# A change to a kernel

A Trainium2 kernel in Tile for eight cores. Each change is traced through the code before it is run; then its result is given, and at the end why.

## The inputs

From the reference program:

~~~python
kernel_name = 'mk_prb_d1_jaxref_r8_18aa20'
~~~

The reference program's inputs, by name, type and shape, before any split over the cores:

~~~text
L0_attn_x: bfloat16 [2, 1024, 256]
L0_attn_wq_down: bfloat16 [256, 192]
L0_attn_wq_nope: bfloat16 [192, 2048]
L0_attn_wq_rope: bfloat16 [192, 1024]
L0_attn_wkv_down: bfloat16 [256, 64]
L0_attn_wv_up: bfloat16 [64, 3072]
L0_attn_wk_nope: bfloat16 [64, 2048]
L0_attn_wk_rope: bfloat16 [64, 1024]
L0_attn_wo: bfloat16 [3072, 256]
L0_ffn_gate_w: bfloat16 [32, 256]
L0_ffn_w_gate_proj: bfloat16 [32, 96, 256]
L0_ffn_w_up_proj: bfloat16 [32, 96, 256]
L0_ffn_w_down_proj: bfloat16 [32, 256, 96]
~~~

## The kernel

This version passes the check below.

~~~python
import numpy as np
import ml_dtypes
import concourse.bass as bass
import concourse.tile as tile
from concourse import mybir
from concourse.kernels.custom_comms.mesh import tile_mesh_allgather_device, tile_mesh_alltoall_device
BF = mybir.dt.bfloat16
F32 = mybir.dt.float32
ACT = mybir.ActivationFunctionType
ALU = mybir.AluOpType
AX = mybir.AxisListType
ET = mybir.EngineType
G4 = ("core_b", "hbm")
CORES = [list(range(8))]
def input_shard_spec():
    return {
        "L0_attn_x": ("core_a", None, None),
        "L0_attn_wq_nope": (None, G4),
        "L0_attn_wq_rope": (None, G4),
        "L0_attn_wv_up": (None, G4),
        "L0_attn_wk_nope": (None, G4),
        "L0_attn_wk_rope": (None, G4),
        "L0_attn_wo": (G4, None),
        "L0_ffn_w_gate_proj": (G4, None, None),
        "L0_ffn_w_up_proj": (G4, None, None),
        "L0_ffn_w_down_proj": (G4, None, None),
    }
def _tables():
    inv = 1.0 / 10000.0 ** (np.arange(0, 64, 2, dtype=np.float32) / np.float32(64))
    fr = np.outer(np.arange(1024, dtype=np.float32), inv).astype(np.float32)
    c = np.cos(fr).T
    s = np.sin(fr).T
    cos = np.concatenate([c, c, c, c], 0)
    sin = np.concatenate([-s, s, -s, s], 0)
    return cos.astype(ml_dtypes.bfloat16), sin.astype(ml_dtypes.bfloat16)
def _consts():
    k = np.zeros((128, 160), np.float32)
    k[:, 0:128] = np.eye(128)
    for r in range(8):
        for p in range(16):
            k[r * 16 + p, 128 + (r // 4) * 16 + p] = 1.0
    return k.astype(ml_dtypes.bfloat16)
def kernel(tc, ins, outs):
    nc = tc.nc
    out = outs[0]
    x = ins["L0_attn_x"]
    SCALE = 1.0 / 192.0**0.5
    RLO, RHI = 1e-30, 1e25
    cos_np, sin_np = _tables()
    cos_d = nc.inline_tensor(cos_np, name="ropecos")
    sin_d = nc.inline_tensor(sin_np, name="ropesin")
    k_d = nc.inline_tensor(_consts(), name="kconsts")
    with (
        tc.tile_pool(name="cst", bufs=1) as cp,
        tc.tile_pool(name="wrk", bufs=3) as wp,
        tc.tile_pool(name="pss", bufs=2, space=bass.MemoryType.PSUM) as psS,
        tc.tile_pool(name="psa", bufs=2, space=bass.MemoryType.PSUM) as psA,
        tc.tile_pool(name="psb", bufs=2, space=bass.MemoryType.PSUM) as psB,
        nc.allow_non_contiguous_dma(reason="weight layouts"),
    ):
        def big():
            return psS.tile([128, 1024], F32, name="s")
        def pa(dt=F32):
            return psA.tile([128, 512 if dt == F32 else 1024], dt, name="a")
        def pb(dt=F32):
            return psB.tile([128, 512 if dt == F32 else 1024], dt, name="b")
        xs = cp.tile([128, 8, 256], BF, name="xs")
        xv = x[0].rearrange("(j p) c -> p j c", p=128)
        nc.sync.dma_start(out=xs[:, 0:4, :], in_=xv[:, 0:4, :])
        nc.sync.dma_start(out=xs[:, 4:8, :], in_=xv[:, 4:8, :])
        kc = cp.tile([128, 160], BF, name="kc")
        nc.scalar.dma_start(out=kc[:], in_=k_d[:, :])
        ident = kc[:, 0:128]
        sel = kc[:, 128:160]
        wqd = cp.tile([128, 2, 192], BF, name="wqd")
        nc.scalar.dma_start(out=wqd[:], in_=ins["L0_attn_wq_down"].rearrange("(h c) r -> c h r", c=128))
        wkn = cp.tile([64, 512], BF, name="wkn")
        nc.sync.dma_start(out=wkn[:], in_=ins["L0_attn_wk_nope"][:, :])
        wqn = cp.tile([96, 2, 512], BF, name="wqn")
        nc.scalar.dma_start(out=wqn[:], in_=ins["L0_attn_wq_nope"].rearrange("(h r) n -> r h n", r=96))
        gw = cp.tile([32, 256], BF, name="gw")
        nc.scalar.dma_start(out=gw[:], in_=ins["L0_ffn_gate_w"][:, :])
        wg = cp.tile([128, 6, 256], BF, name="wg")
        wu = cp.tile([128, 6, 256], BF, name="wu")
        nc.sync.dma_start(out=wg[:], in_=ins["L0_ffn_w_gate_proj"].rearrange("e i c -> (e i) c").rearrange("(p k) c -> p k c", k=6))
        wqr = cp.tile([96, 2, 256], BF, name="wqr")
        nc.sync.dma_start(out=wqr[:], in_=ins["L0_attn_wq_rope"].rearrange("(h r) n -> r h n", r=96))
        wkvd = cp.tile([128, 2, 2, 64], BF, name="wkvd")
        nc.sync.dma_start(out=wkvd[:, :, 0, :], in_=ins["L0_attn_wkv_down"].rearrange("(h c) r -> c h r", c=128))
        wkr = cp.tile([128, 256], BF, name="wkr")
        for lo in (0, 64):
            nc.gpsimd.dma_start(out=wkr[lo:lo + 64, :], in_=ins["L0_attn_wk_rope"][:, :])
        nc.sync.dma_start(out=wu[:], in_=ins["L0_ffn_w_up_proj"].rearrange("e i c -> (e i) c").rearrange("(p k) c -> p k c", k=6))
        cosT = cp.tile([128, 1024], BF, name="cosT")
        sinT = cp.tile([128, 1024], BF, name="sinT")
        nc.sync.dma_start(out=cosT[:], in_=cos_d[:, :])
        nc.sync.dma_start(out=sinT[:], in_=sin_d[:, :])
        wd = cp.tile([128, 2, 8, 96], BF, name="wd")
        for hh in range(2):
            nc.sync.dma_start(out=wd[:, hh, :, :], in_=ins["L0_ffn_w_down_proj"][:, hh * 128:(hh + 1) * 128, :].rearrange("e c i -> c e i"))
        wvu = cp.tile([64, 768], BF, name="wvu")
        nc.gpsimd.dma_start(out=wvu[:], in_=ins["L0_attn_wv_up"][:, :])
        wo = cp.tile([96, 8, 256], BF, name="wo")
        nc.sync.dma_start(out=wo[:], in_=ins["L0_attn_wo"].rearrange("(n d) c -> d n c", d=96))
        mhalf = cp.tile([128, 8], F32, name="mhalf")
        nc.gpsimd.memset(mhalf[:], -0.5)
        va = cp.tile([128, 8, 65], BF, name="va")
        nc.gpsimd.memset(va[:, :, 64:65], 1.0)
        pid = nc.vector.partition_id()
        loc0 = nc.vector.snap((pid % 4) * 8)
        st = cp.tile([128, 8, 6], F32, name="st")
        mv = cp.tile([128, 8, 2], F32, name="mv")
        rstd = cp.tile([128, 8], F32, name="rstd")
        nbias = cp.tile([128, 8], F32, name="nbias")
        xn = cp.tile([128, 8, 256], BF, name="xn")
        xnT = cp.tile([128, 2, 1024], BF, name="xnT")
        wqdT = cp.tile([96, 2, 256], BF, name="wqdT")
        gwT = cp.tile([128, 2, 32], BF, name="gwT")
        wknT = cp.tile([128, 4, 64], BF, name="wknT")
        chT = cp.tile([128, 4, 256], BF, name="chT")
        bq = cp.tile([128, 2, 2, 2, 64], BF, name="bq")
        wqrP = cp.tile([128, 2, 256], BF, name="wqrP")
        wkrP = cp.tile([128, 4, 2, 32], BF, name="wkrP")
        wgT = cp.tile([128, 2, 6, 2, 128], BF, name="wgT")
        wgTf = wgT[:].rearrange("p a b k e -> p (a b k) e")
        wdT = cp.tile([128, 6, 256], BF, name="wdT")
        wvT = cp.tile([96, 2, 4, 64], BF, name="wvT")
        wvo = cp.tile([128, 2, 256], BF, name="wvo")
        latT = cp.tile([128, 1024], BF, name="latT")
        KT = cp.tile([128, 4, 1024], BF, name="KT")
        QT = cp.tile([128, 4, 1024], BF, name="QT")
        hT = cp.tile([128, 6, 1024], BF, name="hT")
        wexp = cp.tile([128, 1024], BF, name="wexp")
        vcopy = lambda o, i: nc.vector.tensor_copy(out=o, in_=i)
        acopy = lambda o, i: nc.scalar.copy(o, i)
        with tc.manual_schedule(engines={ET.PE, ET.Activation, ET.Pool, ET.DVE}):
            def bn(j):
                nc.vector.bn_stats(out=st[:, j, :], in_=xs[:, j, :])
            def ag(j):
                nc.vector.bn_aggr(out=mv[:, j, :], in_=st[:, j, :])
            def rs_(hf):
                sl = slice(4 * hf, 4 * hf + 4)
                nc.vector.tensor_scalar(rstd[:, sl], mv[:, sl, 1], 1e-5, None, ALU.add)
                nc.gpsimd.tensor_tensor(out=rstd[:, sl], in0=rstd[:, sl], in1=mhalf[:, sl], op=ALU.pow)
            def xn_(hf):
                for j in range(4 * hf, 4 * hf + 4):
                    nc.vector.tensor_scalar(xn[:, j, :], xs[:, j, :], mv[:, j, 0:1], rstd[:, j:j + 1], ALU.subtract, ALU.mult)
            def xtrans(hf, ev):
                pt = pa(BF)
                for ch in range(2):
                    for jj in range(4):
                        nc.tensor.transpose(pt[:, ch * 512 + jj * 128: ch * 512 + (jj + 1) * 128], xn[:, 4 * hf + jj, ch * 128:(ch + 1) * 128], ident)
                ev(xnT[:, :, hf * 512:(hf + 1) * 512], pt[:].rearrange("p (a b) -> p a b", a=2))
            blocks = [(w, ch, k) for w in range(2) for k in range(6) for ch in range(2)]
            def wtrans(n0, ev):
                pt = pb(BF)
                for n in range(8):
                    w, ch, k = blocks[n0 + n]
                    nc.tensor.transpose(pt[:, n * 128:(n + 1) * 128], (wg, wu)[w][:, k, ch * 128:(ch + 1) * 128], ident)
                ev(wgTf[:, n0:n0 + 8, :], pt[:].rearrange("p (a b) -> p a b", a=8))
            def wdtrans(k0, nk, ev):
                pt = pb(BF)
                for k in range(nk):
                    for hh in range(2):
                        nc.tensor.transpose(pt[:, k * 256 + hh * 128:k * 256 + (hh + 1) * 128], wd[:, hh, :, :].rearrange("p e (i k) -> p (e i) k", k=6)[:, :, k0 + k], ident)
                ev(wdT[:, k0:k0 + nk, :], pt[:, 0:nk * 256].rearrange("p (a b) -> p a b", a=nk))
            junk = cp.tile([128, 512], BF, name="junk")
            nc.vector.memset(junk[:], 0.0)
            pj = big()
            for i in range(9):
                nc.tensor.matmul(pj[:, 0:512], junk[:, 0:128], junk[:], start=True, stop=True)
            bn(0)
            for j in range(1, 8):
                bn(j)
                ag(j - 1)
                if j == 4:
                    rs_(0)
            ag(7)
            rs_(1)
            xn_(0)
            xn_(1)
            nc.gpsimd.tensor_copy(out=wkvd[:, :, 1, :], in_=wkvd[:, :, 0, :])
            for j in range(2):
                wv_ = wkr[:].rearrange("p (h f j) -> p h f j", h=4, j=2)[:, :, :, j]
                nc.gpsimd.tensor_copy(out=wkrP[:, :, j, :], in_=wv_)
            ptw = pb(BF)
            for ch in range(2):
                for q in range(2):
                    nc.tensor.transpose(ptw[0:96, (q * 2 + ch) * 128:(q * 2 + ch + 1) * 128], wqd[:, ch, q * 96:(q + 1) * 96], ident)
            acopy(wqdT[:].rearrange("p a b -> p (a b)"), ptw[0:96, 0:512])
            ptn = pa(BF)
            for h in range(4):
                nc.tensor.transpose(ptn[:, h * 64: (h + 1) * 64], wkn[:, h * 128:(h + 1) * 128], ident[0:64, 0:64])
            acopy(wknT[:].rearrange("p a b -> p (a b)"), ptn[:, 0:256])
            for i in range(4):
                nc.tensor.matmul(pj[:, 0:512], junk[:, 0:128], junk[:], start=True, stop=True)
            pc = big()
            for h in range(4):
                for q in range(2):
                    nc.tensor.matmul(pc[:, h * 256:(h + 1) * 256], wqn[:, q, h * 128:(h + 1) * 128], wqdT[:, q, :], start=q == 0, stop=q == 1)
            acopy(chT[:], pc[:].rearrange("p (a b) -> p a b", a=4))
            w0 = []
            wtrans(0, lambda o, i: w0.append((o, i)))
            ptg = psS.tile([128, 2048], BF, name="s")
            for ch in range(2):
                nc.tensor.transpose(ptg[:, ch * 32: ch * 32 + 32], gw[:, ch * 128:(ch + 1) * 128], ident[0:32, 0:32])
            vcopy(gwT[:].rearrange("p a b -> p (a b)"), ptg[:, 0:64])
            xtrans(0, acopy)
            pr = pb()
            for ch in range(2):
                for q in range(2):
                    nc.tensor.matmul(pr[:, ch * 256:(ch + 1) * 256], wqdT[:, q, ch * 128:(ch + 1) * 128], wqr[:, q, :], start=q == 0, stop=q == 1)
            xtrans(1, vcopy)
            for j in range(2):
                acopy(wqrP[:].rearrange("p a (h j f) -> p (a h) j f", h=4, j=2)[:, :, j, :],
                      pr[:].rearrange("p (ah f j) -> p ah f j", ah=8, j=2)[:, :, :, j])
            acopy(*w0[0])
        with tc.manual_schedule(engines={ET.SP}):
            pb_ = pa()
            for h in range(4):
                for ch in range(2):
                    o = ch * 256 + (h // 2) * 128 + (1 - h % 2) * 64
                    nc.tensor.matmul(pb_[:, o:o + 64], chT[:, h, ch * 128:(ch + 1) * 128], wknT[:, h, :], start=True, stop=True)
            def unit(u):
                J, k = 1 - u // 6, u % 6
                js = slice(J * 512, (J + 1) * 512)
                pg = pa()
                pu = pb()
                for ch in range(2):
                    nc.tensor.matmul(pg[:], wgT[:, 0, k, ch, :], xnT[:, ch, js], start=ch == 0, stop=ch == 1)
                for ch in range(2):
                    nc.tensor.matmul(pu[:], wgT[:, 1, k, ch, :], xnT[:, ch, js], start=ch == 0, stop=ch == 1)
                th = wp.tile([128, 512], F32, name="th", bufs=3)
                sg = wp.tile([128, 512], BF, name="sg", bufs=3)
                uw = wp.tile([128, 512], BF, name="uw", bufs=8)
                nc.scalar.activation(th[:], pg[:], ACT.Tanh, scale=0.5)
                nc.vector.scalar_tensor_tensor(out=sg[:], in0=th[:], scalar=1.0, in1=pg[:], op0=ALU.add, op1=ALU.mult)
                nc.vector.tensor_tensor(out=uw[:], in0=pu[:], in1=sg[:], op=ALU.mult)
                (nc.vector if u > 9 or u < 1 or u % 2 else nc.gpsimd).tensor_tensor(out=hT[:, k, js], in0=uw[:], in1=wexp[:, js], op=ALU.mult)
            ropes = {}
            def rope_start(which, pair, t2eng=None):
                pp = big()
                for J in range(2):
                    o = pp[:, J * 512:(J + 1) * 512]
                    if which == "k":
                        nc.tensor.matmul(o, wkrP[J * 64:J * 64 + 64, 2 * pair:2 * pair + 2, :, :].rearrange("p a b c -> p (a b c)"), latT[J * 64:J * 64 + 64, J * 512:(J + 1) * 512], start=True, stop=True)
                    else:
                        for ch in range(2):
                            nc.tensor.matmul(o, wqrP[:, ch, pair * 128:(pair + 1) * 128], xnT[:, ch, J * 512:(J + 1) * 512], start=ch == 0, stop=ch == 1)
                raw = wp.tile([128, 1024], BF, name="raw")
                acopy(raw[:], pp[:])
                sw = wp.tile([128, 1024], BF, name="sw")
                for a in range(4):
                    b = a ^ 1
                    (nc.gpsimd if a > 1 and which == "q" and pair == 0 else nc.sync).dma_start(out=sw[b * 32:(b + 1) * 32, :], in_=raw[a * 32:(a + 1) * 32, :])
                t2 = wp.tile([128, 1024], BF, name="t2")
                ropes[which, pair] = (raw, sw, t2)
            def rope_t2(which, pair, eng):
                raw, sw, t2 = ropes[which, pair]
                eng.tensor_tensor(out=t2[:], in0=sw[:], in1=sinT[:], op=ALU.mult)
            def rope_mul(which, pair, eng=None):
                raw, sw, t2 = ropes[which, pair]
                t1 = wp.tile([128, 1024], BF, name="t1", bufs=4)
                (eng or nc.gpsimd).tensor_tensor(out=t1[:], in0=raw[:], in1=cosT[:], op=ALU.mult)
                ropes[which, pair] = (t1, sw, t2)
            def rope_end(which, pair):
                dst = KT if which == "k" else QT
                t1, sw, t2 = ropes[which, pair]
                for q in range(2):
                    s = slice(q * 64, (q + 1) * 64)
                    nc.vector.tensor_tensor(out=dst[s, 2 * pair + q, :], in0=t1[s, :], in1=t2[s, :], op=ALU.add)
            def qabs(pair):
                pp = big()
                for J in range(2):
                    for ch in range(2):
                        nc.tensor.matmul(pp[:, J * 512:(J + 1) * 512], bq[:, ch, pair, :, :].rearrange("p a b -> p (a b)"), xnT[:, ch, J * 512:(J + 1) * 512], start=ch == 0, stop=ch == 1)
                acopy(QT[64:128, 2 * pair, :], pp[64:128, :])
                (vcopy if pair else acopy)(QT[0:64, 2 * pair + 1, :], pp[0:64, :])
            rope_start("q", 0)
            pk = big()
            pl = pa()
            for J in range(2):
                for ch in range(2):
                    nc.tensor.matmul(pk[:, J * 512:(J + 1) * 512], wkvd[:, ch, :, :].rearrange("p a b -> p (a b)"), xnT[:, ch, J * 512:(J + 1) * 512], start=ch == 0, stop=ch == 1)
            for j in range(8):
                for ch in range(2):
                    nc.tensor.matmul(pl[:, j * 32:(j + 1) * 32], xnT[:, ch, j * 128:(j + 1) * 128], gwT[:, ch, :], start=ch == 0, stop=ch == 1)
            lg = cp.tile([128, 8, 32], F32, name="lg")
            vcopy(lg[:].rearrange("p a b -> p (a b)"), pl[:, 0:256])
            acopy(latT[:], pk[:])
            acopy(bq[:].rearrange("p a b c d -> p (a b c d)"), pb_[:])
            rope_start("k", 0)
            for lo in (0, 64):
                hh = KT[lo:lo + 64, :, :].rearrange("p (a b) t -> p a b t", b=2)[:, :, 1 - lo // 64, :]
                nc.gpsimd.dma_start(out=hh, in_=latT[lo:lo + 64, :].unsqueeze(1).broadcast_to([64, 2, 1024]))
            top = cp.tile([128, 8, 8], F32, name="top")
            for j in range(8):
                nc.vector.max(out=top[:, j, :], in_=lg[:, j, :])
            lgl = cp.tile([128, 8, 8], F32, name="lgl")
            vcopy(lgl[:], lg[:, :, bass.ds(loc0, 8)])
            dt_ = cp.tile([128, 8, 16], F32, name="dt_")
            mx = top[:, :, 0:1].broadcast_to([128, 8, 8])
            nc.vector.tensor_tensor(out=dt_[:, :, 0:8], in0=top[:], in1=mx, op=ALU.subtract)
            nc.vector.tensor_tensor(out=dt_[:, :, 8:16], in0=lgl[:], in1=mx, op=ALU.subtract)
            ex = cp.tile([128, 8, 16], F32, name="ex")
            nc.scalar.activation(ex[:], dt_[:], ACT.Exp)
            rope_mul("q", 0)
            rope_mul("k", 0)
            qabs(0)
            msk = cp.tile([128, 8, 8], F32, name="msk")
            nc.vector.tensor_tensor(out=msk[:], in0=lgl[:], in1=top[:, :, 7:8].broadcast_to([128, 8, 8]), op=ALU.is_ge)
            sm = cp.tile([128, 8], F32, name="sm")
            nc.vector.tensor_reduce(out=sm[:], in_=ex[:, :, 0:8], axis=AX.X, op=ALU.add)
            nc.vector.tensor_tensor(out=msk[:], in0=msk[:], in1=ex[:, :, 8:16], op=ALU.mult)
            nc.vector.reciprocal(out=sm[:], in_=sm[:])
            nc.vector.scalar_tensor_tensor(out=msk[:], in0=msk[:], scalar=0.5, in1=sm[:].unsqueeze(2).broadcast_to([128, 8, 8]), op0=ALU.mult, op1=ALU.mult)
            wrep = cp.tile([128, 64, 16], BF, name="wrep")
            vcopy(wrep[:], msk[:].rearrange("p a b -> p (a b)").unsqueeze(2).broadcast_to([128, 64, 16]))
            wtrans(8, acopy)
            wtrans(16, acopy)
            rope_t2("q", 0, nc.vector)
            rope_end("q", 0)
            rope_t2("k", 0, nc.vector)
            rope_end("k", 0)
            pv = pa(BF)
            for i in range(8):
                nc.tensor.transpose(pv[:, i * 64:(i + 1) * 64], latT[0:64, i * 128:(i + 1) * 128], ident[0:64, 0:64])
            acopy(va[:, :, 0:64], pv[:, 0:512].rearrange("p (a b) -> p a b", a=8))
            pt = pa(BF)
            for j in range(8):
                nc.tensor.transpose(pt[:, j * 128:(j + 1) * 128], wrep[:, j * 8:(j + 1) * 8, :].rearrange("p a b -> p (a b)"), ident)
            vcopy(wexp[:], pt[:])
            groups = {
                "B": [[(0, 0), (1, 256), (2, 512), (3, 768)]],
                "J": [[(0, 0), (1, 512)], [(2, 0), (3, 512)], [(4, 0), (5, 512), (7, 896)], [(6, 0)]],
            }
            T0 = {"A": 0, "B": 256, "J": 512}
            TN = {"A": 2, "B": 2, "J": 4}
            loc = {}
            pcs = {}
            ctxn = {}
            cT = {}
            po = {}
            part = {}
            rsall = cp.tile([128, 32], F32, name="rsall")
            rscol = {"J": 0, "B": 16, "A": 24}
            def mask(P, off):
                nc.gpsimd.affine_select(out=P[:, off:off + 128], in_=P[:, off:off + 128], pattern=[[1, 128]], compare_op=ALU.is_ge, fill=0.0, base=0, channel_multiplier=-1)
            def smm(ps, blk, h, i, off):
                t0 = max(T0[blk], 128 * i)
                w = T0[blk] + 128 * TN[blk] - t0
                nc.tensor.matmul(ps[:, off:off + w], KT[:, h, i * 128:(i + 1) * 128], QT[:, h, t0:t0 + w], start=True, stop=True)
                return t0, off + w
            def scores(blk, h, g):
                ps = big()
                P = wp.tile([128, 1024], BF, name="P", bufs=12)
                tot = 0
                for i, off in groups[blk][g]:
                    t0, e = smm(ps, blk, h, i, off)
                    loc[blk, h, i] = (P, off, t0)
                    tot = max(tot, e)
                nc.scalar.activation(P[:, 0:tot], ps[:, 0:tot], ACT.Exp, scale=SCALE)
                for i, off in groups[blk][g]:
                    if 128 * i >= T0[blk]:
                        mask(P, off)
            def scoresA(pair):
                ps = big()
                P = wp.tile([128, 1024], BF, name="P", bufs=12)
                for q in range(2):
                    for i, off in ((0, q * 512), (1, q * 512 + 256)):
                        t0, e = smm(ps, "A", 2 * pair + q, i, off)
                        loc["A", 2 * pair + q, i] = (P, off, t0)
                nc.scalar.activation(P[:].rearrange("p (q s) -> p q s", q=2)[:, :, 0:384], ps[:].rearrange("p (q s) -> p q s", q=2)[:, :, 0:384], ACT.Exp, scale=SCALE)
                for q in range(2):
                    mask(P, q * 512)
                    mask(P, q * 512 + 256)
            def pvmm(blk, h, jjs):
                if (blk, h) not in pcs:
                    pcs[blk, h] = pa()
                pc = pcs[blk, h]
                for jj in jjs:
                    j = T0[blk] // 128 + jj
                    for i in range(j + 1):
                        P, off, t0 = loc[blk, h, i]
                        o = off + 128 * j - t0
                        nc.tensor.matmul(pc[:, jj * 65:jj * 65 + 65], P[:, o:o + 128], va[:, i, :], start=i == 0, stop=i == j)
            def norm(blk, h):
                n = TN[blk]
                if blk not in ctxn:
                    ctxn[blk] = cp.tile([128, n, 256], BF, name="ctxn" + blk)
                    cT[blk] = cp.tile([128, 2, n * 128], BF, name="cT" + blk)
                pcv = pcs[blk, h][:, 0:n * 65].rearrange("p (a b) -> p a b", a=n)
                c0 = rscol[blk] + h * n
                rs = rsall[:, c0:c0 + n]
                nc.vector.reciprocal(out=rs, in_=pcv[:, :, 64])
                nc.vector.tensor_tensor(out=ctxn[blk][:, :, h * 64:(h + 1) * 64], in0=pcv[:, :, 0:64], in1=rs.unsqueeze(2).broadcast_to([128, n, 64]), op=ALU.mult)
            def ctxT(blk, pair):
                n = TN[blk]
                pt = pa(BF)
                for jj in range(n):
                    nc.tensor.transpose(pt[:, jj * 128:(jj + 1) * 128], ctxn[blk][:, jj, pair * 128:(pair + 1) * 128], ident)
                vcopy(cT[blk][:, pair, :], pt[:, 0:n * 128])
            def tailA():
                pc = big()
                pcv = pc[:].rearrange("p (h j b) -> p h j b", h=4, j=2)
                rs = rsall[:, 24:32].rearrange("p (h j) -> p h j", h=4)
                ctxn["A"] = cp.tile([128, 2, 256], BF, name="ctxnA")
                cT["A"] = cp.tile([128, 2, 256], BF, name="cTA")
                cv = ctxn["A"][:].rearrange("p j (h c) -> p h j c", h=4)
                for hp in range(2):
                    for h in (2 * hp, 2 * hp + 1):
                        for j in range(2):
                            for i in range(j + 1):
                                P, off, t0 = loc["A", h, i]
                                o = off + 128 * j - t0
                                nc.tensor.matmul(pcv[:, h, j, 0:65], P[:, o:o + 128], va[:, i, :], start=i == 0, stop=i == j)
                    sl = slice(2 * hp, 2 * hp + 2)
                    nc.vector.reciprocal(out=rs[:, sl, :], in_=pcv[:, sl, :, 64])
                    nc.vector.tensor_tensor(out=cv[:, sl, :, :], in0=pcv[:, sl, :, 0:64], in1=rs[:, sl, :].unsqueeze(3).broadcast_to([128, 2, 2, 64]), op=ALU.mult)
                pt = pa(BF)
                for hp in range(2):
                    for jj in range(2):
                        nc.tensor.transpose(pt[:, hp * 256 + jj * 128:hp * 256 + (jj + 1) * 128], ctxn["A"][:, jj, hp * 128:(hp + 1) * 128], ident)
                    vcopy(cT["A"][:, hp, :], pt[:, hp * 256:(hp + 1) * 256])
            def down(blk, jj):
                po[blk, jj] = pb()
                t = T0[blk] // 128 + jj
                for k in range(6):
                    nc.tensor.matmul(po[blk, jj][:, 0:256], hT[:, k, t * 128:(t + 1) * 128], wdT[:, k, :], start=k == 0, stop=False)
            def proj(blk, jj):
                for pair in range(2):
                    nc.tensor.matmul(po[blk, jj][:, 0:256], cT[blk][:, pair, jj * 128:(jj + 1) * 128], wvo[:, pair, :], start=False, stop=pair == 1)
            XB = {"J0": ("J", 0, 2), "J1": ("J", 2, 2), "B": ("B", 0, 2), "A0": ("A", 0, 1), "A1": ("A", 1, 1)}
            XE = {"B": 4}
            def check_sums():
                okr = cp.tile([128, 32], F32, name="okr")
                okn = cp.tile([128, 1], F32, name="okn")
                part["B"] = cp.tile([128, 516], BF, name="partB")
                nc.vector.tensor_scalar(okr[:], rsall[:], RLO, None, ALU.is_ge)
                nc.vector.scalar_tensor_tensor(out=okr[:], in0=rsall[:], scalar=RHI, in1=okr[:], op0=ALU.is_le, op1=ALU.mult)
                nc.vector.tensor_reduce(out=okn[:], in_=okr[:], axis=AX.X, op=ALU.add)
                nc.vector.tensor_scalar(part["B"][:, 512:516], okn[:].broadcast_to([128, 4]), -1.0, 32.0, ALU.mult, ALU.add)
            def evac(x, q):
                blk, j0, n = XB[x]
                if x not in part:
                    part[x] = cp.tile([128, n * 256 + XE.get(x, 0)], BF, name="part" + x)
                nc.vector.scalar_tensor_tensor(out=part[x][:, q * 256:(q + 1) * 256], in0=xs[:, T0[blk] // 128 + j0 + q, :], scalar=0.25, in1=po[blk, j0 + q][:, 0:256], op0=ALU.mult, op1=ALU.add)
            def finish(x, qs=None):
                blk, j0, n = XB[x]
                for q in qs or range(n):
                    down(blk, j0 + q)
                    proj(blk, j0 + q)
                    evac(x, q)
            got = {}
            red = {}
            every = {}
            def send(x):
                w = XB[x][2] * 256 + XE.get(x, 0)
                if x not in got:
                    got[x] = cp.tile([128, w], BF, name="got" + x)
                tile_mesh_alltoall_device(tc, got[x][:], part[x][:], "R (S p) f -> S (R p) f", replica_groups=CORES, stream=x)
            def reduce(x):
                blk, j0, n = XB[x]
                t0 = T0[blk] + 128 * j0
                h = n * 128
                w = n * 256 + XE.get(x, 0)
                if x not in red:
                    red[x] = cp.tile([32, w], BF, name="red" + x)
                    every[x] = cp.tile([128, 2, w], BF, name="every" + x)
                for q in range(2):
                    e = w if q else h
                    ps = pa() if blk == "A" else big()
                    nc.tensor.matmul(ps[0:32, 0:e - q * h], sel, got[x][:, q * h:e], start=True, stop=True)
                    (vcopy if q and (blk in "AB" or x == "J1") else acopy)(red[x][:, q * h:e], ps[0:32, 0:e - q * h])
                tile_mesh_allgather_device(tc, every[x][:], red[x][:], "R (b p) f -> S (R p) b f", {"b": 2}, replica_groups=CORES, stream=x + "g")
            def store(x, eng=None):
                blk, j0, n = XB[x]
                t0 = T0[blk] + 128 * j0
                eng = eng or nc.sync
                if n == 1:
                    eng.dma_start(out=out[:, t0:t0 + 128, :].rearrange("b p c -> p b c"), in_=every[x][:, :, 0:256])
                else:
                    for b in range(2):
                        (nc.gpsimd if b and x == "B" else eng).dma_start(out=out[b, t0:t0 + 256, :].rearrange("(j p) c -> p j c", p=128), in_=every[x][:, b, 0:512].rearrange("p (j c) -> p j c", j=2))
            def exact_attention():
                Qf = QT[:].rearrange("p h t -> p (h t)")
                Kf = KT[:].rearrange("p h t -> p (h t)")
                with tc.For_i(0, 4, 1) as h:
                    for j in range(8):
                        blk = "A" if j < 2 else "B" if j < 4 else "J"
                        jj = j - T0[blk] // 128
                        w = 128 * (j + 1)
                        ps = big()
                        for s0 in range(0, w, 512):
                            e = min(w, s0 + 512)
                            nc.tensor.matmul(ps[:, s0:e], Qf[:, bass.ds(h * 1024 + j * 128, 128)], Kf[:, bass.ds(h * 1024 + s0, e - s0)], start=True, stop=True)
                        sc = wp.tile([128, 1024], F32, name="sc", bufs=2)
                        vcopy(sc[:, 0:w], ps[:, 0:w])
                        nc.gpsimd.affine_select(out=sc[:, j * 128:w], in_=sc[:, j * 128:w], pattern=[[-1, 128]], compare_op=ALU.is_ge, fill=-3.4e38, base=0, channel_multiplier=1)
                        mx_ = wp.tile([128, 1], F32, name="mx_")
                        nc.vector.tensor_reduce(out=mx_[:], in_=sc[:, 0:w], axis=AX.X, op=ALU.max)
                        nc.vector.tensor_scalar(sc[:, 0:w], sc[:, 0:w], mx_[:], None, ALU.subtract)
                        P = wp.tile([128, 1024], BF, name="P", bufs=12)
                        nc.scalar.activation(P[:, 0:w], sc[:, 0:w], ACT.Exp, scale=SCALE)
                        pt = pa(BF)
                        for i in range(j + 1):
                            nc.tensor.transpose(pt[:, i * 128:(i + 1) * 128], P[:, i * 128:(i + 1) * 128], ident)
                        PT = wp.tile([128, 1024], BF, name="P", bufs=12)
                        vcopy(PT[:, 0:w], pt[:, 0:w])
                        pc = pa()
                        for i in range(j + 1):
                            nc.tensor.matmul(pc[:, 0:65], PT[:, i * 128:(i + 1) * 128], va[:, i, :], start=i == 0, stop=i == j)
                        ri = wp.tile([128, 1], F32, name="ri")
                        nc.vector.reciprocal(out=ri[:], in_=pc[:, 64:65])
                        nc.vector.tensor_scalar(ctxn[blk][:, jj, bass.ds(h * 64, 64)], pc[:, 0:64], ri[:], None, ALU.mult)
                for blk in ("J", "B", "A"):
                    ctxT(blk, 0)
                    ctxT(blk, 1)
                for x in XB:
                    finish(x)
                    send(x)
                    reduce(x)
                    store(x, nc.gpsimd if XB[x][2] == 2 else nc.sync)
            def wvprep1():
                pt = pb(BF)
                for h in range(4):
                    for q in range(2):
                        nc.tensor.transpose(pt[0:96, (q * 4 + h) * 64:(q * 4 + h + 1) * 64], wvu[:, h * 192 + q * 96:h * 192 + (q + 1) * 96], ident[0:64, 0:64])
                vcopy(wvT[:].rearrange("p q h l -> p (q h l)"), pt[0:96, 0:512])
            def wvprep2():
                pw = pa()
                for h in range(4):
                    for q in range(2):
                        nc.tensor.matmul(pw[(h % 2) * 64:(h % 2) * 64 + 64, (h // 2) * 256:(h // 2 + 1) * 256], wvT[:, q, h, :], wo[:, 2 * h + q, :], start=q == 0, stop=q == 1)
                acopy(wvo[:].rearrange("p a b -> p (a b)"), pw[:])
            wvprep1()
            wdtrans(0, 4, acopy)
            rope_start("q", 1)
            rope_t2("q", 1, nc.gpsimd)
            rope_start("k", 1)
            rope_t2("k", 1, nc.gpsimd)
            fill = {
                (0, 2): [lambda: rope_mul("q", 1)],
                (0, 3): [lambda: rope_mul("k", 1)],
                (1, 0): [lambda: qabs(1), lambda: wdtrans(4, 2, acopy)],
                (2, 1): [wvprep2],
            }
            fu = {(0, 0): 0, (0, 1): 1, (0, 2): 2, (0, 3): 3, (1, 0): 4, (1, 2): 5, (1, 3): 6, (2, 0): 7, (2, 2): 8, (2, 3): 9, (3, 0): 10, (3, 2): 11}
            fill.setdefault((1, 0), []).extend([lambda: rope_end("q", 1)])
            fill.setdefault((1, 1), []).extend([lambda: rope_end("k", 1)])
            for h in range(4):
                for g in range(4):
                    scores("J", h, g)
                    if h > 0 and g == 1:
                        pvmm("J", h - 1, [0, 1])
                    if h > 0 and g == 2:
                        pvmm("J", h - 1, [2, 3])
                        norm("J", h - 1)
                    for f in fill.get((h, g), []):
                        f()
                    if (h, g) in fu:
                        unit(fu[h, g])
                if h == 2:
                    ctxT("J", 0)
            scoresA(0)
            pvmm("J", 3, [0, 1])
            scoresA(1)
            pvmm("J", 3, [2, 3])
            norm("J", 3)
            scores("B", 0, 0)
            scores("B", 1, 0)
            tailA()
            scores("B", 2, 0)
            ctxT("J", 1)
            scores("B", 3, 0)
            for h in range(4):
                pvmm("B", h, [0, 1])
                norm("B", h)
            finish("J0")
            send("J0")
            finish("J1")
            send("J1")
        with tc.manual_schedule(engines={ET.PE, ET.Activation, ET.DVE}):
            reduce("J0")
            store("J0")
            ctxT("B", 0)
            ctxT("B", 1)
            check_sums()
            finish("B", [0])
            reduce("J1")
            store("J1")
            finish("B", [1])
            send("B")
            finish("A0")
            send("A0")
            finish("A1")
            send("A1")
            reduce("B")
            reduce("A0")
            reduce("A1")
            store("B")
            store("A0")
            store("A1", nc.scalar)
        ones = cp.tile([128, 1], BF, name="ones")
        nc.gpsimd.memset(ones[:], 1.0)
        pf = pb()
        nc.tensor.matmul(pf[0:1, 0:2], ones[:], every["B"][:, :, 512], start=True, stop=True)
        bad = cp.tile([1, 1], mybir.dt.int32, name="bad")
        badf = cp.tile([1, 1], F32, name="badf")
        nc.vector.tensor_reduce(out=badf[:], in_=pf[0:1, 0:2], axis=AX.X, op=ALU.add)
        vcopy(bad[:], badf[:])
        nbad = nc.values_load(bad[:], skip_runtime_bounds_check_because="only compared with zero, never used as an address")
        with tc.If(nbad > 0):
            exact_attention()
~~~

## The check

Each version is built for the chip and then run in the instruction-level simulator with its race detector on. The run must end, and the outputs must be finite and agree with the reference within bounds. A version can fail by a data race, a semaphore race, a deadlock, NaN or inf, wrong values, a read of memory that it has not written, or a refusal by the build. The simulator fills memory that was never written with NaN and refuses most reads of bytes that still belong to an earlier tile. Tile gives a tile its slot at its first write; tiles of one tag take their slots in the order in which the code first writes them, while other ready work may be reordered; a deadlock over slots is found when the kernel is built.

## Change 1, to the kernel above

~~~diff
--- before.py
+++ after.py
@@ -585,10 +585,12 @@
             store("J0")
             ctxT("B", 0)
             ctxT("B", 1)
+            down("B", 0)
+            proj("B", 0)
+            reduce("J1")
+            evac("B", 0)
+            store("J1")
             check_sums()
-            finish("B", [0])
-            reduce("J1")
-            store("J1")
             finish("B", [1])
             send("B")
             finish("A0")
~~~

### Trace

1. Hunk, line by line.
- `finish("B", [0])` is split into `down("B", 0)`, `proj("B", 0)` and `evac("B", 0)`. These touch one `pb()` PSUM tile, `hT`, `wdT`, `cT["B"]`, `wvo`, `xs` and `part["B"]`.
- `reduce("J1")` now sits between the projection and the evacuation. It touches `got["J1"]`, two `big()` tiles, `red["J1"]` and `every["J1"]`.
- `store("J1")` follows the evacuation.
- `check_sums()` moves from before `finish("B", [0])` to after `store("J1")`. It touches `okr`, `okn`, `rsall` and the dictionary entry `part["B"]`.

2. `down("B", 0)` and `proj("B", 0)`. The first takes `po["B", 0] = pb()`, and its six matmuls run with `start=k == 0, stop=False`. `proj` adds two with `start=False, stop=pair == 1`. Operands: t = 256//128 + 0 = 2, so `hT[:, k, 256:384]`, and `cT["B"][:, pair, 0:128]`, written by `ctxT("B", 0)` and `ctxT("B", 1)` just above. This is the same matmul sequence as inside `finish`, and all names are bound.

3. Does the open `b` tile clash with `reduce("J1")`? XB gives ("J", 2, 2), so blk is "J" and `ps = pa() if blk == "A" else big()` picks tag `s` in pool `pss`. The group in `b` is closed by `stop=pair == 1` before the reduce matmuls, and live tiles own different banks. Tag `b` has two slots; the next user is `down("B", 1)`, after `evac("B", 0)`. The slot question closes there, with no cycle.

4. Does holding the evacuation behind `reduce("J1")` make a wait cycle? On PE the reduce matmuls need `got["J1"]`, filled by `send("J1")` from the previous block. On DVE, `vcopy if q and (... x == "J1")` waits for the q = 1 matmul, then `evac("B", 0)` follows. `send("J1")` needs `part["J1"]`, evacuated earlier. Nothing in that chain waits on `part["B"]`, so it only costs time.

5. Who creates `part["B"]`? Before the change `check_sums()` ran first: `part["B"] = cp.tile([128, 516], BF, name="partB")`. `evac` then met `if x not in part:` with "B" present, and both evacuations wrote into that tile.
After the change `evac("B", 0)` runs first. "B" is not in `part`, so `part[x] = cp.tile([128, n * 256 + XE.get(x, 0)], BF, name="part" + x)` runs: n = 2 and XE gives 4, so 516 columns, name `partB`. The widths agree, so the guard looks harmless at this point. Call this tile T1; the evacuation writes T1 columns 0:256.

6. What does `check_sums()` do afterwards? Its assignment has no guard: it calls `cp.tile([128, 516], BF, name="partB")` again and replaces the dictionary entry. Call the new tile T2. The pool `cst` has `bufs=1`, and the same name shares the slot, as `name="P"` and `name="s"` do elsewhere. T2 takes its slot at its first write, `nc.vector.tensor_scalar(part["B"][:, 512:516], ...)`. T1's only access is the evacuation, earlier on the same DVE order, so T1 is released and the slot is granted. There is no deadlock: nothing later names T1.

7. Which columns of T2 are written before it is read?
- `check_sums()`: 512:516.
- `finish("B", [1])` reaches `evac("B", 1)` with "B" present: columns 256:512.
- Columns 0:256: no writer. `evac("B", 0)` ran once, into T1.
Then `send("B")` passes `part[x][:]`, all 516 columns, to `tile_mesh_alltoall_device`. Columns 0:256 of T2 have never been written as T2; the bytes there are those of T1, an earlier tile.

8. Could those bytes count as valid because T1's data still sit at the same address? The check refuses most reads of bytes that still belong to an earlier tile, and this one is likely among them, so the right numbers do not save it. If the two tiles got separate space instead, T2 columns 0:256 would hold the never-written NaN fill, and the read would still be of unwritten memory.

9. Remaining places. `store("J1")` reads `every["J1"]`, written by the gather in `reduce("J1")`, whose position before it is kept. `check_sums()` reads `rsall`: columns 0:16 from J, 16:24 from B, 24:32 from A, all written in the previous block. Both close.

10. Weighing. The split of the matmul group, the banks and the queue orders hold. The certain fault, on every schedule, is the second `partB` tile: `send("B")` reads a 256-column half that was written only under the discarded tile. The forecast is a refused read of an earlier tile's bytes at the all-to-all of stream "B". NaN further on would only follow if that read were let through.

Verdict before the run: it reads memory that it has not written, or goes out of bounds (chance of passing: 3 in 100).

### Result

The version read memory that it had not written, or went out of bounds.

~~~text
concourse.bass_interp.WorkerFailure: Worker process crashed during simulation: 1 (exit code 1), 2 (exit code 1), 3 (exit code 1), 4 (exit code 1), 5 (exit code 1), 6 (exit code 1), 7 (exit code 1), 8 (exit code 1)
Worker 1 raised RuntimeError: Attempt to read data for sbuf tensor partB_1132 (id: 146) accessed memory that's potentially conflicting with
- partB_1126 (line 446, id: 143)
(The other workers' errors are in this exception's `raised`, and on stderr.)
~~~

## Trying a fix

Steps 5 to 8 found this fault. The message's partB_1132 (id 146) is step 6's T2 from `check_sums()`, read by `send("B")`; partB_1126 (id 143) is T1 from `evac("B", 0)`. The unguarded assignment must reuse the tile already in `part`.

~~~diff
--- before.py
+++ after.py
@@ -436,5 +436,6 @@
                 okr = cp.tile([128, 32], F32, name="okr")
                 okn = cp.tile([128, 1], F32, name="okn")
-                part["B"] = cp.tile([128, 516], BF, name="partB")
+                if "B" not in part:
+                    part["B"] = cp.tile([128, 516], BF, name="partB")
                 nc.vector.tensor_scalar(okr[:], rsall[:], RLO, None, ALU.is_ge)
                 nc.vector.scalar_tensor_tensor(out=okr[:], in0=rsall[:], scalar=RHI, in1=okr[:], op0=ALU.is_le, op1=ALU.mult)
~~~

With the guard, one 516-column `partB` receives columns 0:256, then 512:516, then 256:512, all before `send("B")`. No tile or space is added, and the moved calls keep their order. `rsall` is complete before `check_sums()`. The later evacuation of the `b` tile waits on nothing that needs stream B, so a hidden deadlock or race is unlikely. Chance of passing: 95 in 100.

The patched version passed the check.

The run confirms that one guarded `partB` passes with the split, the delayed evacuation and the late `check_sums()` all in place; it was not run on a chip. The patch cures the fault and gives up no part of the change. "The unguarded assignment must reuse the tile" is too strong: one allocation placed before `evac("B", 0)`, with none in `check_sums()`, would also serve. That variant was not run.

## Why change 1 failed

The deciding rule, that most reads of an earlier tile's bytes are refused, is the check's, shown in the message. Before the change `check_sums()` ran ahead of both evacuations, so `evac` found "B" present and its guard kept one tile.

On a chip the stale bytes would likely be the right ones, because the second tile reuses the address and nothing printed overwrites columns 0:256 in between; the slot's hand-over puts the second tile's first write after that evacuation, but the send has no dependency of its own on the write of those columns. This was not run on a chip.

The trace in hindsight. The forecast was right, by the real cause. Steps 5 to 7 decided it and hold: the guarded allocation in `evac`, the unguarded one in `check_sums()`, and the count of written columns. Step 8's refusal is what the message says; its alternative of separate space is ruled out by the named conflict. The NaN in step 10's last sentence would need that separate space too: at the shared address, a read that was let through would find T1's values, not the fill. Step 6's slot grant without deadlock is borne out, since the program was built and simulated.

Steps 3, 4 and 9 are supported by the patched version, which keeps `reduce("J1")` between `proj("B", 0)` and `evac("B", 0)` and `check_sums()` after `store("J1")`. The trace named no second fault, and the passing run showed none.

To carry over. When a call is moved past another that shares a dictionary of tiles, check which of them allocates unconditionally: a late unguarded `tile()` replaces the entry and leaves what was written in the old tile. A full-width read of the new tile then meets columns that nothing wrote in it, unless they are written again first; under the same name in a pool with `bufs=1`, these are bytes of the old tile.
